# A change to a kernel

A Trainium2 kernel in Tile. Each change is traced through the code before it is run; then its result is given, and at the end why.

## The inputs

From the reference program:

~~~python
kernel_name = 'mk_sandwich_d1_jaxref_r2_46a774'
_drawn_inputs = setup_inputs
def setup_inputs(seed: int=0):
    np.random.seed(seed)
    _w = jnp.asarray
    def _L0_attn_setup():
        import jax, jax.numpy as jnp
        import numpy as np
        from jax import lax
        B, T, D, H = (4, 2048, 512, 16)
        d = D // H
        key = jax.random.key(seed)
        k0, k1, k2, k3, k4 = jax.random.split(key, 5)
        s = 1.0 / np.sqrt(D)
        x = jax.random.normal(k0, (B, T, D), dtype=jnp.float32)
        Wv = jax.random.normal(k1, (D, D), dtype=jnp.float32) * s
        Wo = jax.random.normal(k2, (D, D), dtype=jnp.float32) * s
        Wg = jax.random.normal(k3, (H, D), dtype=jnp.float32) * s
        Wb = jax.random.normal(k4, (H, D), dtype=jnp.float32) * s
        return {'x': x, 'Wv': Wv, 'Wo': Wo, 'Wg': Wg, 'Wb': Wb}
    _L0_attn_in = _L0_attn_setup()
    def _L0_ffn_setup():
        import jax, jax.numpy as jnp
        import numpy as np
        LN_EPS = 0.001
        EPS = 1e-05
        QB = 128.0
        def ste_round(x):
            return x + jax.lax.stop_gradient(jnp.round(x) - x)
        key = jax.random.key(seed)
        k1, k2 = jax.random.split(key)
        x = jax.random.normal(k1, (4, 4096, 512), dtype=jnp.float32)
        weight = jax.random.normal(k2, (512, 512), dtype=jnp.float32) * 0.02
        ln_gamma = jnp.ones((512,), dtype=jnp.float32)
        ln_beta = jnp.zeros((512,), dtype=jnp.float32)
        return {'x': x, 'weight': weight, 'ln_gamma': ln_gamma, 'ln_beta': ln_beta}
    _L0_ffn_in = _L0_ffn_setup()
    _d = {'L0_attn_x': _L0_attn_in['x'], 'L0_attn_Wv': _L0_attn_in['Wv'], 'L0_attn_Wo': _L0_attn_in['Wo'], 'L0_attn_Wg': _L0_attn_in['Wg'], 'L0_attn_Wb': _L0_attn_in['Wb'], 'L0_ffn_weight': _L0_ffn_in['weight'], 'L0_ffn_ln_gamma': _L0_ffn_in['ln_gamma'], 'L0_ffn_ln_beta': _L0_ffn_in['ln_beta']}
    _x0 = _d['L0_attn_x']
    _d['L0_attn_x'] = jax.random.normal(jax.random.fold_in(jax.random.key(seed), 1), (4, 4096, 512), dtype=_x0.dtype)
    del _x0
    return _d
def setup_inputs(seed=0):
    import zlib
    import numpy as np
    out = dict(_drawn_inputs(seed))
    spreads = {'L0_ffn_ln_gamma': (1.0, 0.2), 'L0_ffn_ln_beta': (0.0, 0.1)}
    factors = {}
    for name, (base, spread) in spreads.items():
        noise = np.random.default_rng([zlib.crc32(name.encode()), seed]).standard_normal(out[name].shape)
        drawn = base * np.exp(spread * noise) if base else spread * noise
        out[name] = jnp.asarray(drawn.astype(out[name].dtype))
    for name, factor in factors.items():
        out[name] = (out[name] * factor).astype(out[name].dtype)
    return out
~~~

## The kernel

This version passes the check below.

~~~python
from contextlib import ExitStack
import concourse.bass as bass
import concourse.tile as tile
from concourse import bass_isa, mybir
from concourse.masks import make_identity
from concourse._compat import with_exitstack
F32 = mybir.dt.float32
AF = mybir.ActivationFunctionType
ALU = mybir.AluOpType
AX = mybir.AxisListType
P = 128
LN_EPS_OUTER = 1e-5
LN_EPS_FFN = 1e-3
EPS = 1e-5
QB = 128.0
ROUND = 12582912.0
@with_exitstack
def kernel_body(
    ctx: ExitStack,
    tc: tile.TileContext,
    x: bass.AP,
    wv: bass.AP,
    wo: bass.AP,
    wg: bass.AP,
    wb: bass.AP,
    wf: bass.AP,
    ln_g: bass.AP,
    ln_b: bass.AP,
    out: bass.AP,
):
    nc = tc.nc
    B, T, D = x.shape
    H = wg.shape[0]
    DH = D // H
    KC = D // P
    NU = T // DH
    HQ = P // DH
    NQ = H // HQ
    assert D == 512 and DH == 32 and HQ == B == 4 and T % (4 * DH) == 0
    const = ctx.enter_context(tc.tile_pool(name="const", bufs=1))
    dram = ctx.enter_context(tc.tile_pool(name="dram", bufs=1, space=bass.MemoryType.DRAM))
    psum = ctx.enter_context(tc.tile_pool(name="psum", bufs=4, space=bass.MemoryType.PSUM))
    x1_d = dram.tile([NU, P, D], F32, name="x1_d")
    xn_d = dram.tile([NU, P, D], F32, name="xn_d")
    h_d = dram.tile([NU, P, D], F32, name="h_d")
    v_d = dram.tile([NU, P, D], F32, name="v_d")
    def bank(name):
        return psum.tile([P, 512], F32, tag="bank", name=name)
    def quad(name):
        return psum.tile([P, 4, 512], F32, tag="quad", name=name, bufs=1)
    ident = const.tile([P, P], F32, name="ident")
    make_identity(nc, ident)
    mhalf = const.tile([P, H], F32, name="mhalf")
    nc.gpsimd.memset(mhalf, -0.5)
    gmax = const.tile([P, NU], F32, name="gmax")
    negm = const.tile([P, NU], F32, name="negm")
    lng = const.tile([P, KC], F32, name="lng")
    lnb = const.tile([P, KC], F32, name="lnb")
    wq = const.tile([P, KC, D], F32, name="wq")
    beta = const.tile([P, 1], F32, name="beta")
    eps2 = const.tile([P, 1], F32, name="eps2")
    def bcast(ap, shape, axis):
        return ap.unsqueeze(axis).to_broadcast(shape)
    def quarters(b):
        return slice(b * DH, (b + 1) * DH)
    def power(pool, t, name):
        r = pool.tile([P, 1], F32, tag="rstd", name=f"rstd_{name}")
        nc.gpsimd.tensor_tensor(r, t, mhalf[:, 0:1], ALU.pow)
        return r
    def rstd_of(pool, var, eps, name):
        t = pool.tile([P, 1], F32, tag="vpe", name=f"vpe_{name}")
        nc.gpsimd.tensor_scalar_add(t, var, eps)
        return power(pool, t, name)
    def mean_var(pool, src, name):
        st = pool.tile([P, 6], F32, tag="st", name=f"st_{name}")
        nc.vector.bn_stats(st, src)
        mv = pool.tile([P, 2], F32, tag="mv", name=f"mv_{name}")
        nc.vector.bn_aggr(mv, st)
        return mv
    with ExitStack() as ph1:
        once = ph1.enter_context(tc.tile_pool(name="once", bufs=1))
        mneg = once.tile([P, DH], F32, name="mneg")
        diag = once.tile([P, DH], F32, name="diag")
        nc.gpsimd.memset(mneg, -1.0)
        nc.gpsimd.memset(diag, 1.0)
        for b in range(B):
            s = quarters(b)
            nc.gpsimd.affine_select(
                out=mneg[s, :], in_=mneg[s, :], compare_op=ALU.is_gt, fill=0.0,
                base=0, pattern=[[1, DH]], channel_multiplier=-1,
            )
        S = once.tile([P, B, NQ, P], F32, name="state")
        NBD = 2
        tbds = []
        for i in range(NBD):
            tbds.append(once.tile([P, H, P], F32, name=f"tbd_{i}"))
        wvbT = once.tile([P, KC, D + 2 * H], F32, name="wvbT")
        woT = once.tile([P, KC, D], F32, name="woT")
        wk = ph1.enter_context(tc.tile_pool(name="wk", bufs=2))
        stat = ph1.enter_context(tc.tile_pool(name="stat", bufs=6))
        cx = [{} for _ in range(NU)]
        sizes = [4, 6, 6]
        NP = 4
        sizes += [2 * NP] * ((NU - sum(sizes)) // (2 * NP))
        firsts = [sum(sizes[:g]) for g in range(len(sizes))]
        assert sum(sizes) == NU
        pairs = {}
        by_seq = "p k (b t) -> p k b t"
        by_head = "p (h d) -> p h d"
        half = D // 2
        HH = H // 2
        def load(i):
            xt = wk.tile([P, D], F32, tag="x", name=f"x_{i}", bufs=4)
            cx[i]["x"] = xt
            for b in range(B):
                nc.sync.dma_start(out=xt[quarters(b), :], in_=x[b, i * DH : (i + 1) * DH, :])
        def x_stats(i):
            cx[i]["mv"] = mean_var(stat, cx[i]["x"], f"a{i}")
        def x_norm(i):
            my = cx[i]
            mv = my.pop("mv")
            rs = rstd_of(stat, mv[:, 1:2], LN_EPS_OUTER, f"a{i}")
            nc.gpsimd.tensor_scalar_mul(negm[:, i : i + 1], mv[:, 0:1], -1.0)
            nb = stat.tile([P, 1], F32, tag="nb", name=f"nb_a{i}")
            nc.gpsimd.tensor_tensor(nb, negm[:, i : i + 1], rs, ALU.mult)
            my["rs"], my["nb"] = rs, nb
        def keys(i):
            my = cx[i]
            my["h"] = wk.tile([P, D], F32, tag="h", name=f"h_{i}")
            nc.scalar.activation(my["h"], my.pop("x"), AF.Identity, bias=my["nb"], scale=my["rs"])
            nc.sync.dma_start(out=h_d[i], in_=my["h"])
        def keys_turn(i):
            my = cx[i]
            h = my["h"]
            ps = bank(f"ps_hT_{i}")
            for k in range(KC):
                nc.tensor.transpose(ps[:, k * P : (k + 1) * P], h[:, k * P : (k + 1) * P], ident)
            hT = wk.tile([P, KC, P], F32, tag="hT", name=f"hT_{i}", bufs=3)
            hN = wk.tile([P, KC, P], F32, tag="hN", name=f"hN_{i}", bufs=3)
            my["hT"], my["hN"] = hT, hN
            nc.scalar.copy(hT.rearrange("p k t -> p (k t)"), ps)
            nc.scalar.copy(
                hN.rearrange(by_seq, b=B)[:, :, :, : DH - 1],
                ps.rearrange("p (k b t) -> p k b t", k=KC, b=B)[:, :, :, 1:],
            )
            if i > 0:
                nc.gpsimd.tensor_copy(
                    cx[i - 1]["hN"].rearrange(by_seq, b=B)[:, :, :, DH - 1 :],
                    hT.rearrange(by_seq, b=B)[:, :, :, 0:1],
                )
            if i == NU - 1:
                nc.gpsimd.memset(hN.rearrange(by_seq, b=B)[:, :, :, DH - 1 :], 0.0)
        def key_squares(i):
            my = cx[i]
            my["sq"] = wk.tile([P, D], F32, tag="sq", name=f"sq_{i}", bufs=1)
            nc.scalar.activation(my["sq"], my.pop("h"), AF.Square)
        def key_sums(i):
            my = cx[i]
            my["ss"] = stat.tile([P, H], F32, tag="ss", name=f"ss_{i}")
            nc.vector.tensor_reduce(
                my["ss"], my.pop("sq").rearrange(by_head, h=H), AX.X, ALU.add
            )
        def key_norms(i):
            my = cx[i]
            ss = my.pop("ss")
            nc.gpsimd.tensor_scalar_max(ss, ss, 1e-24)
            rn = stat.tile([P, H], F32, tag="rn", name=f"rn_{i}")
            nc.gpsimd.tensor_tensor(rn, ss, mhalf, ALU.pow)
            nrm = stat.tile([P, H], F32, tag="nrm", name=f"nrm_{i}")
            nc.gpsimd.tensor_tensor(nrm, ss, rn, ALU.mult)
            my["rn"], my["nrm"] = rn, nrm
        def values(i):
            my = cx[i]
            if i == 0:
                ps = bank("ps_g0")
                for k in range(KC):
                    nc.tensor.matmul(
                        ps[:, :H], lhsT=my["hT"][:, k, :], rhs=wvbT[:, k, D + H :],
                        start=(k == 0), stop=(k == KC - 1),
                    )
                my["gate"] = once.tile([P, H], F32, name="g0")
                nc.scalar.activation(my["gate"], ps[:, :H], AF.Sigmoid)
            my["v"] = wk.tile([P, D], F32, tag="v", name=f"v_{i}")
            my["ps_v"] = ps = bank(f"ps_v1_{i}")
            for k in range(KC):
                nc.tensor.matmul(
                    ps[:, : half + 2 * H], lhsT=my["hN"][:, k, :], rhs=wvbT[:, k, half:],
                    start=(k == 0), stop=(k == KC - 1),
                )
            gb = stat.tile([P, 2, H], F32, tag="gb", name=f"gb_{i}")
            nc.scalar.activation(
                gb, ps[:, half : half + 2 * H].rearrange("p (a h) -> p a h", a=2), AF.Sigmoid
            )
            gr = stat.tile([P, H], F32, tag="gr", name=f"gr_{i}", bufs=22)
            first = my["gate"] if i == 0 else cx[i - 1]["gate"]
            nc.sync.dma_start(out=gr[1:, :], in_=gb[: P - 1, 1, :])
            nc.sync.dma_start(
                out=gr[::DH, :], in_=first[(0 if i == 0 else DH - 1) :: DH, :]
            )
            my["beta"], my["gate"], my["gr"] = gb[:, 0, :], gb[:, 1, :], gr
        def values_out(i, lo):
            my = cx[i]
            s = slice(lo, lo + half)
            hs = slice(lo // DH, lo // DH + HH)
            nc.vector.tensor_tensor(
                my["v"][:, s].rearrange(by_head, h=HH),
                my.pop("ps_v")[:, :half].rearrange(by_head, h=HH),
                bcast(my["nrm"][:, hs], [P, HH, DH], 2), ALU.mult,
            )
            if lo == 0:
                nc.sync.dma_start(out=v_d[i], in_=my.pop("v"))
        def values_rest(i):
            my = cx[i]
            my["ps_v"] = ps = bank(f"ps_v0_{i}")
            for k in range(KC):
                nc.tensor.matmul(
                    ps[:, :half], lhsT=my["hN"][:, k, :], rhs=wvbT[:, k, :half],
                    start=(k == 0), stop=(k == KC - 1),
                )
        def masks(i):
            return nc.vector if i < sizes[0] else nc.gpsimd
        def writes(i):
            my = cx[i]
            bet = stat.tile([P, H], F32, tag="bet", name=f"bet_{i}", bufs=22)
            nc.gpsimd.tensor_tensor(bet, my["beta"], my["rn"], ALU.mult)
            nc.gpsimd.tensor_tensor(bet, bet, my["rn"], ALU.mult)
            my["bet"] = bet
            mb = wk.tile([P, H, DH], F32, tag="mb", name=f"mb_{i}", bufs=1)
            masks(i).tensor_tensor(
                mb.rearrange("p (j q) t -> p j q t", j=HQ),
                bcast(bet.rearrange("p (q j) -> p j q", j=HQ), [P, HQ, NQ, DH], 3),
                mneg.unsqueeze(1).unsqueeze(1).to_broadcast([P, HQ, NQ, DH]), ALU.mult,
            )
            my["mb"] = mb
        def gates(i):
            gr = cx[i]["gr"]
            nc.gpsimd.tensor_tensor(gr, gr, cx[i]["rn"], ALU.mult)
        def grams(i):
            my = cx[i]
            hT = my["hT"]
            my["ps_g"] = ps = quad(f"ps_gram_{i}")
            for q in range(NQ):
                for j in range(HQ):
                    rows = quarters(j)
                    nc.tensor.matmul(
                        ps[:, j, q * P : (q + 1) * P], lhsT=hT[rows, q, :],
                        rhs=hT[rows, q, :], start=True, stop=True,
                    )
        def blocks(i):
            my = cx[i]
            if i % 2 == 0:
                pairs[i // 2] = wk.tile(
                    [P, 2, H, DH], F32, tag="nat", name=f"nat_{i}", bufs=NP + 1
                )
            nat = pairs[i // 2][:, i % 2]
            ps = my.pop("ps_g")
            for b in range(B):
                s = quarters(b)
                nc.scalar.copy(
                    nat[s].rearrange("p (j q) t -> p j q t", j=HQ),
                    ps[s].rearrange("p j (q t) -> p j q t", q=NQ)[:, :, :, s],
                )
            my["nat"] = nat
        def masked(i):
            nat = cx[i].pop("nat")
            masks(i).tensor_tensor(nat, nat, cx[i].pop("mb"), ALU.mult)
        def invert(g):
            np_ = sizes[g] // 2
            pair = firsts[g] // 2
            na = wk.tile([P, NP, DH, DH], F32, tag="na", name=f"na_{g}", bufs=1)[:, :np_]
            def into(a):
                nc.vector.transpose(na[:, a], pairs.pop(pair + a).rearrange("p u h t -> p t (u h)"))
            def product(s, prs):
                m = DH - 1 - s
                pr = wk.tile([P, NP * (DH // 2) ** 2], F32, tag="pr", name=f"pr_{g}_{s}", bufs=1)
                prs[s] = pr[:, : np_ * m * s].rearrange("p (a t n) -> p a t n", a=np_, n=s)
                nc.vector.tensor_tensor(
                    prs[s], bcast(na[:, :, s + 1 :, s], [P, np_, m, s], 3),
                    bcast(na[:, :, s, :s], [P, np_, m, s], 2), ALU.mult,
                )
            def add(s, prs):
                nc.vector.tensor_tensor(
                    na[:, :, s + 1 :, :s], na[:, :, s + 1 :, :s], prs.pop(s), ALU.add
                )
            def ones():
                nc.vector.tensor_copy(
                    na.rearrange("p a t s -> p a (t s)")[:, :, :: DH + 1],
                    bcast(diag, [P, np_, DH], 1),
                )
            def out(a):
                q = wk.tile([P, 2, H, DH], F32, tag="q", name=f"q_{g}_{a}", bufs=NP + 1)
                nc.vector.transpose(q.rearrange("p u h t -> p t (u h)"), na[:, a])
                for w in range(2):
                    cx[2 * (pair + a) + w]["q"] = q[:, w]
            START = 190
            prs = {}
            ops = [(2 * DH * DH, into, (a,)) for a in range(np_)]
            for s in range(1, DH - 1):
                size = START + np_ * s * (DH - 1 - s)
                ops += [(size, product, (s, prs)), (size, add, (s, prs))]
            ops += [(START, ones, ())] + [(2 * DH * DH, out, (a,)) for a in range(np_)]
            whole = sum(o[0] for o in ops)
            for size, f, args in ops:
                f(*args)
                yield size / whole
        inv = {"ops": None, "done": 0.0, "due": 0.0, "steps": 1}
        def inverses(share):
            inv["due"] += share / inv["steps"]
            while inv["ops"] is not None and inv["done"] < inv["due"] - 1e-9:
                d = next(inv["ops"], None)
                if d is None:
                    inv["ops"] = None
                else:
                    inv["done"] += d
        def fetch(i):
            my = cx[i]
            for t, src in (("h", h_d), ("v", v_d)):
                my[t] = wk.tile([P, D], F32, tag=f"{t}2", name=f"{t}2_{i}", bufs=3)
                nc.sync.dma_start(out=my[t], in_=src[i])
        def expand(i):
            q = cx[i].pop("q")
            for b in range(B):
                s = quarters(b)
                nc.scalar.copy(tbds[i % NBD][s, :, s], q[s])
        def apply(i):
            my = cx[i]
            tbd = tbds[i % NBD]
            psu = bank(f"ps_u_{i}")
            psw = bank(f"ps_w_{i}")
            for qq in range(NQ):
                for src, ps in ((my["v"], psu), (my["h"], psw)):
                    for j in range(HQ):
                        hd = qq * HQ + j
                        nc.tensor.matmul(
                            ps[quarters(j), qq * P : (qq + 1) * P],
                            lhsT=src[:, hd * DH : (hd + 1) * DH], rhs=tbd[:, j * NQ + qq, :],
                            start=True, stop=True,
                        )
            ut = wk.tile([P, NQ, P], F32, tag="ut", name=f"ut_{i}", bufs=1)
            nc.scalar.copy(ut.rearrange("p q t -> p (q t)"), psu)
            wt = wk.tile([P, NQ, P], F32, tag="wt", name=f"wt_{i}", bufs=1)
            nc.scalar.mul(wt.rearrange("p q t -> p (q t)"), psw, -1.0)
            my["ut"], my["wt"] = ut, wt
        def errors(i):
            my = cx[i]
            ut, wt = my.pop("ut"), my.pop("wt")
            ps = bank(f"ps_f_{i}")
            for q in range(NQ):
                nc.tensor.matmul(
                    ps[:, q * P : (q + 1) * P], lhsT=ut[:, q, :], rhs=ident, is_transpose=True,
                    start=(q == 0), stop=False, skip_group_check=True,
                )
            for q in range(NQ):
                for b in range(B):
                    s = quarters(b)
                    nc.tensor.matmul(
                        ps[s, q * P : (q + 1) * P], lhsT=wt[:, q, s], rhs=S[:, b, q, :],
                        start=False, stop=(q == NQ - 1), skip_group_check=True,
                    )
            if i < NU - 1:
                my["e"] = wk.tile([P, D], F32, tag="e", name=f"e_{i}", bufs=1)
                nc.vector.tensor_tensor(
                    my["e"].rearrange(by_head, h=H), ps.rearrange(by_head, h=H),
                    bcast(my["bet"], [P, H, DH], 2), ALU.mult,
                )
            my["o"] = wk.tile([P, D], F32, tag="o", name=f"o_{i}")
            nc.vector.tensor_tensor(my["o"], my["v"], ps, ALU.subtract)
        def outputs(i):
            o3 = cx[i]["o"].rearrange(by_head, h=H)
            nc.gpsimd.tensor_tensor(o3, o3, bcast(cx[i]["gr"], [P, H, DH], 2), ALU.mult)
        def grow(i):
            my = cx[i]
            if i == NU - 1:
                return
            h, e = my["h"], my.pop("e")
            psd = quad(f"ps_ds_{i}")
            for q in range(NQ):
                for b in range(B):
                    s = quarters(b)
                    nc.tensor.matmul(
                        psd[:, b, q * P : (q + 1) * P], lhsT=h[s, q * P : (q + 1) * P],
                        rhs=e[s, q * P : (q + 1) * P], start=True, stop=True,
                    )
            for j in range(HQ):
                s = quarters(j)
                nc.vector.tensor_tensor(
                    S[s, :, :, s], psd[s].rearrange("p b (q d) -> p b q d", q=NQ)[:, :, :, s],
                    S[s, :, :, s], ALU.add,
                )
        def again(i):
            xr = wk.tile([P, D], F32, tag="xr", name=f"xr_{i}", bufs=3)
            cx[i]["xr"] = xr
            for b in range(B):
                nc.sync.dma_start(out=xr[quarters(b), :], in_=x[b, i * DH : (i + 1) * DH, :])
        def turned(i, src, name):
            ps = bank(f"ps_{name}_{i}")
            for k in range(KC):
                nc.tensor.transpose(ps[:, k * P : (k + 1) * P], src[:, k * P : (k + 1) * P], ident)
            return ps
        def squares(i, src, name, **kw):
            junk = wk.tile([P, D], F32, tag="junk", name=f"junk_{name}{i}", bufs=1)
            acc = stat.tile([P, 1], F32, tag="acc", name=f"acc_{name}{i}")
            nc.scalar.activation(junk, src, AF.Square, accum_out=acc, **kw)
            return acc
        def out_turn(i):
            my = cx[i]
            ps = turned(i, my.pop("o"), "oT")
            my["oT"] = wk.tile([P, KC, P], F32, tag="oT", name=f"oT_{i}", bufs=1)
            nc.scalar.copy(my["oT"].rearrange("p k t -> p (k t)"), ps)
        def project(i):
            my = cx[i]
            oT = my.pop("oT")
            my["ps_wo"] = ps = bank(f"ps_wo_{i}")
            for k in range(KC):
                nc.tensor.matmul(
                    ps, lhsT=oT[:, k, :], rhs=woT[:, k, :], start=(k == 0), stop=(k == KC - 1)
                )
            var = squares(i, ps, "b", scale=D**-0.5)
            my["rs_b"] = rstd_of(stat, var, LN_EPS_OUTER, f"b{i}")
        def residual(i):
            my = cx[i]
            x1 = wk.tile([P, D], F32, tag="x1", name=f"x1_{i}", bufs=6)
            nc.vector.scalar_tensor_tensor(
                x1, my.pop("ps_wo"), my.pop("rs_b"), my.pop("xr"), op0=ALU.mult, op1=ALU.add
            )
            nc.sync.dma_start(out=x1_d[i], in_=x1)
            my["x1"] = x1
        def x1_stats(i):
            my = cx[i]
            var = squares(i, my["x1"], "c", bias=negm[:, i : i + 1])
            t = stat.tile([P, 1], F32, tag="vpe", name=f"vpe_c{i}")
            nc.gpsimd.tensor_scalar(
                t, var, (1.0 + LN_EPS_FFN) / D, LN_EPS_OUTER * LN_EPS_FFN, ALU.mult, ALU.add
            )
            rs = power(stat, t, f"c{i}")
            nb = stat.tile([P, 1], F32, tag="nb", name=f"nb_c{i}")
            nc.gpsimd.tensor_tensor(nb, negm[:, i : i + 1], rs, ALU.mult)
            my["rs"], my["nb"] = rs, nb
        def x1_norm(i):
            my = cx[i]
            my["h3"] = wk.tile([P, D], F32, tag="h3", name=f"h3_{i}")
            nc.scalar.activation(
                my["h3"], my["x1"], AF.Identity, bias=my["nb"], scale=my["rs"]
            )
        def x1_turn(i):
            my = cx[i]
            ps = turned(i, my.pop("h3"), "xn")
            my["xn"] = xn = wk.tile([P, D], F32, tag="xn", name=f"xn_{i}", bufs=3)
            for k in range(KC):
                nc.scalar.activation(
                    xn[:, k * P : (k + 1) * P], ps[:, k * P : (k + 1) * P], AF.Identity,
                    bias=lnb[:, k : k + 1], scale=lng[:, k : k + 1],
                )
        def largest(i):
            xn = cx[i]["xn"]
            nc.vector.tensor_reduce(
                gmax[:, i : i + 1], xn, AX.X, ALU.max, apply_absolute_value=True
            )
            nc.sync.dma_start(out=xn_d[i], in_=xn)
        def ternary(i):
            my = cx[i]
            xn = my.pop("xn")
            my["ps_y"] = ps = bank(f"ps_y_{i}")
            for k in range(KC):
                nc.tensor.matmul(
                    ps, lhsT=xn[:, k * P : (k + 1) * P], rhs=wq[:, k, :],
                    start=(k == 0), stop=(k == KC - 1),
                )
            var = squares(i, ps, "y", scale=D**-0.5)
            t = stat.tile([P, 1], F32, tag="vpe", name=f"vpe_y{i}")
            nc.gpsimd.tensor_tensor(t, var, eps2, ALU.add)
            my["rs_y"] = power(stat, t, f"y{i}")
        def finish(i):
            my = cx[i]
            y = wk.tile([P, D], F32, tag="y", name=f"y_{i}")
            nc.vector.scalar_tensor_tensor(
                y, my.pop("ps_y"), my.pop("rs_y"), my.pop("x1"), op0=ALU.mult, op1=ALU.add
            )
            for b in range(B):
                nc.sync.dma_start(out=out[b, i * DH : (i + 1) * DH, :], in_=y[quarters(b), :])
        raws = {}
        def bring(name, w):
            r = raws[name] = [
                wk.tile([P, 2, H, DH], F32, tag="q", name=f"raw_{name}{n}", bufs=NP + 1)
                .rearrange("p u h t -> p u (h t)") for n in range(2)
            ]
            src = w.rearrange("(o p) i -> p o i", p=P)
            for n in range(2):
                nc.sync.dma_start(out=r[n], in_=src[:, 2 * n : 2 * n + 2, :])
        def bring_small(name, w):
            raws[name] = wk.tile([P, D], F32, tag="xr", name=f"raw_{name}", bufs=3)[:H]
            nc.sync.dma_start(out=raws[name], in_=w)
        def turn_weight(name, wt, sums=None):
            r = raws.pop(name)
            for k in range(KC):
                ps = bank(f"ps_{name}_{k}")
                for o in range(KC):
                    nc.tensor.transpose(
                        ps[:, o * P : (o + 1) * P], r[o // 2][:, o % 2, k * P : (k + 1) * P], ident
                    )
                if sums is None:
                    nc.scalar.copy(wt[:, k, 0:D], ps)
                else:
                    nc.scalar.activation(
                        wt[:, k, 0:D], ps, AF.Identity, accum_out=sums[:, k : k + 1]
                    )
        def turn_small(name, wt):
            r = raws.pop(name)
            ps = bank(f"ps_{name}")
            for k in range(KC):
                nc.tensor.transpose(
                    ps[:, k * H : (k + 1) * H], r[:, k * P : (k + 1) * P], ident[:H, :H]
                )
            nc.scalar.copy(wt, ps[:, : KC * H].rearrange("p (k h) -> p k h", k=KC))
        def centred(w, sums):
            nc.vector.tensor_scalar_mul(sums, sums, -1.0 / D)
            for k in range(KC):
                nc.scalar.activation(w[:, k, :], w[:, k, :], AF.Identity, bias=sums[:, k : k + 1])
        wm = once.tile([P, KC], F32, name="wm")
        part = once.tile([P, KC], F32, name="part")
        bsum = once.tile([P, 1], F32, name="bsum")
        rbeta = once.tile([P, 1], F32, name="rbeta")
        def ternary_scale():
            nc.vector.tensor_reduce(part, wq, AX.X, ALU.add, apply_absolute_value=True)
            nc.vector.tensor_reduce(bsum, part, AX.X, ALU.add)
            ones = wk.tile([P, D], F32, tag="junk", name="ones", bufs=1)
            nc.gpsimd.memset(ones[:, :P], 1.0 / (D * D))
            ps = bank("ps_beta")
            nc.tensor.matmul(ps[:, 0:1], lhsT=ones[:, :P], rhs=bsum, start=True, stop=True)
            nc.scalar.copy(beta, ps[:, 0:1])
        def ternary_round():
            nc.vector.tensor_scalar_add(rbeta, beta, EPS)
            nc.vector.reciprocal(rbeta, rbeta)
            nc.vector.tensor_scalar(wq, wq, rbeta, ROUND, ALU.mult, ALU.add)
            nc.vector.tensor_scalar(wq, wq, ROUND, 1.0, ALU.subtract, ALU.min)
        def ternary_centre():
            nc.vector.tensor_scalar_max(wq, wq, -1.0)
            nc.vector.tensor_reduce(part, wq, AX.X, ALU.add)
            centred(wq, part)
            nc.vector.tensor_tensor(eps2, beta, beta, ALU.mult)
            nc.vector.reciprocal(eps2, eps2)
            nc.vector.tensor_scalar_mul(eps2, eps2, LN_EPS_OUTER)
        BACK, AHEAD = "chain's unit", "unit of the blocks"
        plan = (
            (AHEAD, 5, load), (BACK, 2, fetch), (BACK, 0, again),
            (BACK, 0, errors), (AHEAD, -1, blocks), (BACK, -1, out_turn), (AHEAD, 2, keys),
            (AHEAD, 1, key_squares), (AHEAD, 0, values), (BACK, -2, x1_stats),
            (BACK, 0, outputs), (AHEAD, -1, masked), (AHEAD, 0, writes),
            (AHEAD, 0, values_out, half), (AHEAD, 1, key_sums), (BACK, 0, grow),
            (BACK, -5, finish),
            (AHEAD, 3, x_stats), (BACK, 2, expand), (BACK, -2, x1_norm), (BACK, -1, project),
            0.15, (BACK, -1, residual),
            (AHEAD, 2, keys_turn), (AHEAD, 1, key_norms), (AHEAD, 3, x_norm),
            (AHEAD, -1, gates), (AHEAD, 0, values_rest), (AHEAD, 0, values_out, 0),
            (BACK, -3, x1_turn), 0.35, (BACK, -3, largest), (BACK, -4, ternary),
            (BACK, 1, apply), (AHEAD, 0, grams), 0.5,
        )
        lead = (
            (AHEAD, 5, load), (AHEAD, 1, key_squares), (AHEAD, 2, keys), (AHEAD, 3, x_stats),
            (AHEAD, 3, x_norm), (AHEAD, 0, values), (AHEAD, 1, key_sums), (AHEAD, 1, key_norms),
            (AHEAD, -1, blocks), (AHEAD, 2, keys_turn), (AHEAD, -1, masked), 0.3,
            (AHEAD, 0, values_out, half), (AHEAD, 0, values_rest), (AHEAD, 0, writes), 0.35,
            (AHEAD, 0, values_out, 0), (AHEAD, -1, gates), (AHEAD, 0, grams), 0.35,
        )
        FAR = 4 * NP + 3
        START = sizes[0] + 6
        steps = [(None, k) for k in range(START)]
        def most(i):
            held = [f - p + 2 * NP + 4 for p, f in zip(firsts, firsts[1:]) if p - 2 >= i]
            return i + min(held + [FAR])
        k = START - 1
        for i in range(-2, NU + 6):
            k += 1
            assert k <= most(i)
            steps.append((i, k))
            if k < most(i + 1) - 1:
                k += 1
                steps.append((None, k))
        at_k = {k: n for n, (_, k) in enumerate(steps)}
        at_i = {i: n for n, (i, _) in enumerate(steps) if i is not None}
        ready = [at_k[f + n] for f, n in zip(firsts, sizes)]
        spans = []
        for g, f in enumerate(firsts):
            begin = max(ready[g], spans[-1][1] if g else 0)
            end = at_i[f - 2]
            if g + 1 < len(sizes):
                end = min(end, max(begin + 1, ready[g + 1]))
            assert begin < end
            spans.append((begin, end))
        traced = nc.cur_bb.bb.instructions
        last = {}
        nosync = mybir.DependencyInfo(mybir.DependencyClass.NoSync, mybir.DependencyReason.DATA)
        done = set()
        def do(f, *args):
            if (f, args) not in done and 0 <= args[0] < NU:
                done.add((f, args))
                f(*args)
        def in_order(seen):
            for ins in traced[seen:]:
                if ins.engine in last:
                    tc.add_manual_dep(ins, last[ins.engine], nosync, reason="in the order given")
                last[ins.engine] = ins.name
            return len(traced)
        seen = len(traced)
        do(load, 0), do(load, 1)
        bring("wv", wv)
        bring_small("wb", wb), bring_small("wg", wg)
        do(load, 2), do(load, 3)
        nc.sync.dma_start(out=wq, in_=wf.rearrange("(k p) u -> p k u", p=P))
        bring("wo", wo)
        with nc.allow_non_contiguous_dma(reason="two short vectors, once"):
            nc.sync.dma_start(out=lng, in_=ln_g.rearrange("(k p) -> p k", p=P))
            nc.sync.dma_start(out=lnb, in_=ln_b.rearrange("(k p) -> p k", p=P))
        nc.vector.memset(S, 0.0)
        for f in (x_stats, x_norm, keys, keys_turn, key_squares):
            do(f, 0)
        for f in (x_stats, x_norm, keys):
            do(f, 1)
        do(load, 4)
        do(key_sums, 0), do(key_norms, 0)
        turn_weight("wv", wvbT)
        do(keys_turn, 1), do(key_squares, 1)
        turn_small("wb", wvbT[:, :, D : D + H])
        turn_small("wg", wvbT[:, :, D + H :])
        do(x_stats, 2), do(x_norm, 2)
        for t_ in tbds:
            nc.vector.memset(t_, 0.0)
        between = {
            0: (ternary_scale,), 1: (lambda: turn_weight("wo", woT, wm), ternary_round),
            2: (lambda: centred(woT, wm), ternary_centre),
        }
        seen = in_order(seen)
        for n, (i, k) in enumerate(steps):
            for g, (begin, end) in enumerate(spans):
                if begin == n:
                    inv.update(ops=invert(g), done=0.0, due=0.0, steps=end - begin)
            for item in lead if i is None else plan:
                if isinstance(item, float):
                    inverses(item)
                    continue
                base = i if item[0] == BACK else k
                if base is not None:
                    do(item[2], base + item[1], *item[3:])
            if any(end == n + 1 for _, end in spans):
                inverses(1.0)
            for f in between.get(n, ()):
                f()
            seen = in_order(seen)
        for n in range(2):
            y = wk.tile([P, D], F32, tag="y", name=f"y_free{n}")
            nc.gpsimd.memset(y[:, 0:1], 0.0)
    with ExitStack() as ph2:
        once = ph2.enter_context(tc.tile_pool(name="once2", bufs=1))
        wk = ph2.enter_context(tc.tile_pool(name="wk2", bufs=1))
        TOP = QB - EPS
        gpart = once.tile([P, 1], F32, name="gpart")
        nc.vector.tensor_reduce(gpart, gmax, AX.X, ALU.max)
        gamma = once.tile([P, 1], F32, name="gamma")
        nc.gpsimd.partition_all_reduce(gamma, gpart, P, bass_isa.ReduceOp.max)
        qs = once.tile([P, 1], F32, name="qs")
        nc.vector.reciprocal(qs, gamma)
        nc.vector.tensor_scalar_mul(qs, qs, QB)
        ys = once.tile([P, 1], F32, name="ys")
        nc.vector.tensor_scalar(ys, gamma, beta, 1.0 / QB, ALU.mult, ALU.mult)
        ys2 = once.tile([P, 1], F32, name="ys2")
        nc.vector.tensor_tensor(ys2, ys, ys, ALU.mult)
        num = once.tile([P, NU], mybir.dt.int32, name="num")
        nc.gpsimd.iota(num, pattern=[[1, NU]], base=0, channel_multiplier=0)
        col = once.tile([P, NU], F32, name="col")
        nc.vector.tensor_copy(col, num)
        nc.gpsimd.iota(num[:, 0:1], pattern=[[1, 1]], base=0, channel_multiplier=1)
        row = once.tile([P, 1], F32, name="row")
        nc.vector.tensor_copy(row, num[:, 0:1])
        ahead = once.tile([P, NU], F32, name="ahead")
        nc.vector.tensor_scalar(ahead, col, row, None, ALU.is_gt)
        ps = bank("ps_gm")
        nc.tensor.transpose(ps[:, :P], gmax, ident)
        umax = once.tile([P, 1], F32, name="umax")
        nc.vector.tensor_reduce(umax, ps[:, :P], AX.X, ALU.max)
        again_ = once.tile([P, 1], F32, name="again")
        nc.vector.tensor_scalar(again_, umax, qs, TOP, ALU.mult, ALU.is_le)
        nc.vector.tensor_scalar(again_, again_, -1.0, 1.0, ALU.mult, ALU.add)
        ps = bank("ps_place")
        nc.tensor.matmul(ps[:, 0:1], lhsT=ahead, rhs=again_, start=True, stop=True)
        place = once.tile([P, 1], F32, name="place")
        nc.vector.tensor_copy(place, ps[:, 0:1])
        hit = once.tile([P, NU + 1], F32, name="hit")
        nc.vector.tensor_scalar(hit[:, :NU], col, place, again_, ALU.is_equal, ALU.mult)
        both = once.tile([P, 2], F32, name="both")
        nc.vector.tensor_copy(both[:, 0:1], row)
        nc.vector.memset(both[:, 1:2], 1.0)
        ps = bank("ps_list")
        nc.tensor.matmul(ps[0:1, :NU], lhsT=both[:, 0:1], rhs=hit[:, :NU], start=True, stop=True)
        nc.tensor.matmul(ps[0:1, NU : NU + 1], lhsT=both[:, 1:2], rhs=again_, start=True, stop=True)
        todo = once.tile([1, NU + 1], mybir.dt.int32, name="todo")
        nc.vector.tensor_copy(todo, ps[0:1, : NU + 1])
        count = nc.values_load(
            todo[0:1, NU : NU + 1], min_val=0, max_val=NU,
            skip_runtime_bounds_check_because="a count of units",
        )
        with tc.For_i(0, count, 1) as n:
            u = nc.values_load(
                todo[0:1, bass.ds(n, 1)], engines=[mybir.EngineType.SP], min_val=0,
                max_val=NU - 1, skip_runtime_bounds_check_because="the number of a unit",
            )
            xq = wk.tile([P, D], F32, tag="xq", name="xq")
            nc.sync.dma_start(out=xq, in_=xn_d[bass.ds(u, 1)].rearrange("o p d -> (o p) d"))
            x1 = wk.tile([P, D], F32, tag="x1", name="x1")
            nc.sync.dma_start(out=x1, in_=x1_d[bass.ds(u, 1)].rearrange("o p d -> (o p) d"))
            nc.vector.tensor_scalar(xq, xq, qs, TOP, ALU.mult, ALU.min)
            nc.vector.tensor_scalar_max(xq, xq, -TOP)
            ps = bank("ps_again")
            for k in range(KC):
                nc.tensor.matmul(
                    ps, lhsT=xq[:, k * P : (k + 1) * P], rhs=wq[:, k, :],
                    start=(k == 0), stop=(k == KC - 1),
                )
            y = wk.tile([P, D], F32, tag="y", name="y_again")
            var = wk.tile([P, 1], F32, tag="var", name="var")
            nc.scalar.activation(y, ps, AF.Square, scale=D**-0.5, accum_out=var)
            nc.gpsimd.tensor_scalar(var, var, ys2, LN_EPS_OUTER, ALU.mult, ALU.add)
            nc.gpsimd.tensor_tensor(var, var, mhalf[:, 0:1], ALU.pow)
            nc.gpsimd.tensor_tensor(var, var, ys, ALU.mult)
            nc.vector.scalar_tensor_tensor(y, ps, var, x1, op0=ALU.mult, op1=ALU.add)
            for b in range(B):
                nc.sync.dma_start(out=out[b, bass.ds(u * DH, DH), :], in_=y[quarters(b), :])
_INS = [
    "L0_attn_x", "L0_attn_Wv", "L0_attn_Wo", "L0_attn_Wg", "L0_attn_Wb",
    "L0_ffn_weight", "L0_ffn_ln_gamma", "L0_ffn_ln_beta",
]
def kernel(**inputs):
    import numpy as _np
    import concourse.bacc as _bacc
    import concourse.tile as _tile
    from concourse import mybir as _mybir
    from concourse.bass_utils import run_bass_kernel_spmd as _run
    nc = _bacc.Bacc("TRN2", target_bir_lowering=False, num_devices=1)
    arrays, args = {}, []
    for name in _INS:
        a = _np.ascontiguousarray(inputs[name])
        arrays[f"in_{name}_dram"] = a
        args.append(nc.dram_tensor(f"in_{name}_dram", a.shape, _mybir.dt.from_np(a.dtype), kind="ExternalInput").ap())
    shape = tuple(inputs["L0_attn_x"].shape)
    args.append(nc.dram_tensor("out_0_dram", shape, _mybir.dt.float32, kind="ExternalOutput").ap())
    with _tile.TileContext(nc, schedule_with_timeline_sim=True) as tc:
        kernel_body(tc, *args)
    r = _run(nc, [arrays], core_ids=[0])
    return r.results[0]["out_0_dram"]
~~~

## The check

Each version is built for the chip and then run in the instruction-level simulator with its race detector on. The run must end, and the outputs must be finite and agree with the reference within bounds. A version can fail by a data race, a semaphore race, a deadlock, NaN or inf, wrong values, a read of memory that it has not written, or a refusal by the build. The simulator fills memory that was never written with NaN and refuses most reads of bytes that still belong to an earlier tile. Tile gives a tile its slot at its first write; tiles of one tag take their slots in the order in which the code first writes them, while other ready work may be reordered; a deadlock over slots is found when the kernel is built.

## Change 1, to the kernel above

~~~diff
--- before.py
+++ after.py
@@ -99,9 +99,10 @@
         wk = ph1.enter_context(tc.tile_pool(name="wk", bufs=2))
         stat = ph1.enter_context(tc.tile_pool(name="stat", bufs=6))
         cx = [{} for _ in range(NU)]
-        sizes = [4, 6, 6]
+        sizes = [4, 4, 6, 6]
         NP = 4
         sizes += [2 * NP] * ((NU - sum(sizes)) // (2 * NP))
+        sizes += [NU - sum(sizes)] * (sum(sizes) < NU)
         firsts = [sum(sizes[:g]) for g in range(len(sizes))]
         assert sum(sizes) == NU
         pairs = {}
~~~

### Trace

1. The diff.
- Hunk 1a: `sizes` starts as [4, 4, 6, 6] instead of [4, 6, 6]. This moves `firsts`, `pairs`, `steps`, `spans`, `most`, and the lifetimes of tags nat, q, gr, bet.
- Hunk 1b: a remainder group is appended. It touches the last `invert` (np_).

2. Sizes. NU = 4096/32 = 128. The sum is 20 and 108//8 = 13 groups of 8, giving 124; the remainder appends [4]. There are 18 groups and the assert holds. firsts = 0, 4, 8, 14, 20, 28, …, 116, 124, all even, so pairs stay whole. np_ = 2, 2, 3, 3, 4…, 2, within NP = 4. `sizes[0]` is still 4, so START = 10 and `masks` is unchanged. No tile shape or `bufs` changes.

3. `most(i)`. Entries are f−p+12 for p−2 ≥ i: p=0:16, p=4:16, p=8:18, p=14:18, p=20..116:20; FAR = 19. So most = i+16 for i ≤ 2, i+18 for i = 3..12, and i+19 afterwards.

4. Steps. Each step advances k by one, so n = k.
- i=−2: k=10; 10<14, filler 11.
- i=−1: 12; 12<15, filler 13.
- i=0: 14; 14<16, filler 15.
- i=1: 16; 16<17 (most(2)=18), filler 17.
- i=2: 18 ≤ 18 holds; 18<20, filler 19.
- i=3: 20; 20<21, filler 21.
- i=4: 22; 22<22 is false. k = i+18 through i=12 (30 ≤ 30), then 30<31, filler 31.
- i=13: 32; k = i+19 from here to i=133 (k=152).

`assert k <= most(i)` holds throughout.

5. Spans. ready = 4, 8, 14, 20, 28, 36, …, 124, 128. at_i[f−2] = 10, 18, 24, 30, 37, 45, …; g16 (f=116) has 133 and g17 (f=124) has 141.
- The spans are (4,8), (8,14), (14,20), (20,28), (28,36), …, g15 (116,124), g16 (124,128), g17 (128,141).
- begin < end holds in every group.
- Is the generator drained? `due` reaches about 1 over the span and is then topped up by `inverses(1.0)` at end = n+1. All ops run before `inv.update` replaces the generator.

6. Does `into` find its pairs complete? `masked(i)` runs at step i+1, and in both `lead` and `plan` it precedes the first float. The group's last unit f+n−1 is masked at step f+n = begin, ahead of `pairs.pop`.

7. Tag nat, 5 slots. Pair p is written by `blocks` at step 2p+1 and needs pair p−5 released.
- g1 pairs 2, 3 are read from step 8; pair 7 is written at 15.
- g2 pairs 4–6 are read near 14; pair 9 comes at 19.
- g3 pairs 7–9 are read near 20; pair 12 comes at 25.
- g4 pairs 10–13: at step 28 pair 14 does not exist yet; it is written at 29 as the fifth. Pair 15 comes at 31. The four `into` ops come first, 8192 out of about 91,700 weight, under one step's 1/8, so they are traced in step 28.

At most five are live.

8. Tag q, 5 slots. The four raw tiles are released by `turn_weight` by step 1. `expand(u)` runs at step at_i[u−2], before the first float. Pair releases come at expand(2p+1):
- pair 0: 12, pair 1: 16, pair 2: 20, pair 3: 23
- pair 4: 25, 5: 27, 6: 29, 7: 32, 8: 34, 9: 36, and then pair p at 2p+18.

q of pair p needs pair p−5 released.
- g0 writes at step 7 and g1 at step 13.
- g2 (pairs 4, 5, 6) writes at step 19 and needs pairs 0 and 1, released at 12 and 16.
- g3 (7, 8, 9) writes at step 27 and needs pairs 2, 3, 4, released at 20, 23, 25.
- g4 (10–13) writes at step 35 and needs pairs 5–8; the last goes at 34.
- g5 (14–17) at 43 needs pair 12, released at 42. The steady state keeps this one-step margin.

9. The shortened g16. Pairs 58–61, span (124,128): the `out` ops are the last 9% of the weight, under the final step's 1/4, so they are traced in step 127. They need pairs 53–56 released. Pair 53 goes at 124 and pair 54 at 126. Pair 55 goes at `expand(111)`, i=109, step 128, and pair 56 at step 130. So `out(2)` (pair 60) at step 127 needs a slot while pairs 55–59 hold all five. `held` models spacing to the next first and does not see this earlier end.

10. Is there a cycle? `in_order` chains each engine in traced order, so every later vector instruction sits behind `out(2)`. The slot frees when `expand(111)`, a set of ScalarE copies in step 128, finishes. Before it in step 128 on ScalarE: `blocks(127)`, then `out_turn(108)`, whose copy needs PE transposes of o_108 (made in step 127), then `x1_stats(107)` (residual from step 127, before the last floats). None of these waits on step-128 vector work yet. `expand(111)` writes `tbds[1]`, last read by `apply(109)` in step 127, so pair 55 may free. `out(3)` then needs `expand(113)` in step 130. ScalarE must first pass step 129's `out_turn(109)`, which needs `my["o"]` from `errors(109)`. That is a vector `tensor_tensor` traced in step 128, behind `out(3)`. The cycle closes: out(3) → expand(113) → out_turn(109) → errors(109) → out(3).

11. Remaining places. g17 (end 141) needs pairs 57 and 58, released at 132 and 134. gr lives from `values(k)` to `outputs`, at most about 20 of 22 slots. bet is similar.

12. Weighing. The Python asserts pass and space is unchanged. The slot cycle on tag q in g16 follows from forced order on every schedule, so the build should report a deadlock before any simulation.

Verdict before the run: it deadlocks (chance of passing: 4 in 100).

### Result

The version deadlocked.

~~~text
DeadlockException: Deadlock detected!
Tile q_16_3_30349 (needed by I-30350, InstStreamTranspose from kernel.py::293) is waiting for a slot of tag 'q' of pool 'wk' (bufs=5); all of that tag's slots are held by q_15_2_29344, q_15_3_29346, q_16_0_30343, q_16_1_30345, q_16_2_30347.
If the tiles on a line above must be live at the same time, raise bufs= for their tag or give some of them another tag.
  line 746, in kernel: with _tile.TileContext(nc, schedule_with_timeline_sim=True) as tc:
~~~

## Trying a fix

Steps 9 and 10 found this. `q_16_3` is pair 61; the holders `q_15_2` and `q_15_3` are pairs 56 and 57, `q_16_0` to `q_16_2` are pairs 58 to 60. The `end` rule must stop ending that span before pair 56's slot is free.

~~~diff
--- before.py
+++ after.py
@@ -586,5 +586,6 @@
             end = at_i[f - 2]
             if g + 1 < len(sizes):
-                end = min(end, max(begin + 1, ready[g + 1]))
+                freed = at_i.get(f + sizes[g] - 2 * NP - 5, -2) + 2
+                end = min(end, max(begin + 1, ready[g + 1], freed))
             assert begin < end
             spans.append((begin, end))
~~~

For g16 `freed` is at_i[111]+2 = 132, under the cap of 133, so its outputs are traced in step 131, after `expand(113)` in step 130. Elsewhere `freed` is at most `ready[g + 1]`: 36 against 36 for g4, 124 against 124 for g15. The last group becomes (132,141) and needs pairs 57 and 58, free from 132 and 134. No space is added. What remains is a second cycle in the tail or another tag, hidden so far. Chance of passing: 88 in 100.

The patched version passed the check.

The run confirms that `freed` cures the fault for the check; the patched version was not run on a chip. The change keeps both its hunks. Group 17's inversion starts at step 132 instead of 128 and spans 9 steps instead of 13. More slots for tag `q`, in `invert` and in `bring`, would be another place to mend, with its space untested.

## Why change 1 failed

A slot of tag `q` is reused `bufs=NP + 1` = 5 tiles later, so its last reader must not depend on work queued behind the new tile's write. In the passing kernel the late groups all have size 8. For each of them but the last, which is not capped, `end` is f+16: the `out` ops fall in step f+15, one step after the needed release at f+14.

On a chip. The build stops while the instructions are being ordered, so no program exists and nothing reaches a chip.

The trace in hindsight. Steps 9 and 10 decided it: the wait of group 16's `out(3)` on pair 56 is the one that the message shows.

Two numbers are false. Step 7 says "about 91,700 weight"; the total is 2·(30·190 + 4·4960) + 2·8192 + 190 = 67,654. Step 9 says "the last 9% of the weight"; the share is 8192/67,654 = 12.1%. Both conclusions survive, since 12.1% is under 1/8 and under 1/4. In the patched version the same share puts the `out` ops in the last of 8 steps.

Step 10's "pair 55 may free" is settled: pair 60 holds a slot, so pair 55 was released.

To carry over. When group sizes change in a schedule whose per-engine order is forced, recompute every span, including the one just before a short remainder group. Check that at each tile's first write a slot of its tag is free, or that the last reader of one of the tiles that hold them does not depend on work queued behind the write.
